# A change to a kernel

A Trainium2 kernel in raw Bass. Each change is traced through the code before it is run; then its result is given, and at the end why.

## The inputs

The reference program's inputs, by name, type and shape:

~~~text
x: float32 [2, 1024, 256]
itok_B_0_7: int32 [2]
itok_B_0_8: int32 [2]
itok_B_0_15: int32 [2]
L0_cond_weight: float32 [8, 256, 256]
L0_cond_bias: float32 [8, 256]
L1_cond_W1: float32 [10, 256, 64]
L1_cond_b1: float32 [10, 64]
L1_cond_W2: float32 [10, 64, 256]
L1_cond_b2: float32 [10, 256]
L1_cond_gamma: float32 [10, 256]
L1_cond_beta: float32 [10, 256]
L2_cond_fc1_w: float32 [1024, 256]
L2_cond_fc1_b: float32 [1024]
L2_cond_fc2_w: float32 [192, 1024]
L2_cond_fc2_b: float32 [192]
L2_cond_experts_w: float32 [16, 64, 1024]
L2_cond_experts_b: float32 [16, 64]
L3_cond_wi: float32 [1024, 256]
L3_cond_wo: float32 [256, 1024]
L3_cond_common_wi_a: float32 [16, 256]
L3_cond_common_wi_b: float32 [1024, 16]
L3_cond_common_wo_a: float32 [16, 1024]
L3_cond_common_wo_b: float32 [256, 16]
L3_cond_experts_wi_a: float32 [8, 16, 256]
L3_cond_experts_wi_b: float32 [8, 1024, 16]
L3_cond_experts_wo_a: float32 [8, 16, 1024]
L3_cond_experts_wo_b: float32 [8, 256, 16]
~~~

## The kernel

This version passes the check below. Parts that the changes do not touch are left out, as marked.

~~~python
from contextlib import ExitStack
import concourse.bass as bass
from concourse import mybir
ALU = mybir.AluOpType
ACT = mybir.ActivationFunctionType
F32 = mybir.dt.float32
F32R = mybir.dt.float32r
I32 = mybir.dt.int32
P = 128
ALPHA = 2.0
LN_EPS = 1e-5
RAW_SLOTS = 5
LOADS_AHEAD = 4
RES_SLOTS = 3
HID_SLOTS = 3
WARM_UP = 8
KEEP_WARM = 9, 5
RANK2 = 32
PHASES = [(2, 0), (2, 1), (3, 0), (2, 2), (3, 1), (2, 3), (3, 2), (3, 3)]
CHUNKS = 8
LAG = 2
def make_plan():
    w0_, fc1_0, fc1_1, fc2_0, fc2_1 = ((0, piece) for piece in ("w0", "fc1_0", "fc1_1", "fc2_0", "fc2_1"))
    plan = [("x_in", 0), ("w_plain", w0_), ("x_in_lo", 0), ("w_hi", w0_), ("w_lo", w0_), ("x_copy", 0), ("x_in", 1),
            ("b0", 0), ("l0", 0), ("x_in_lo", 1), ("x_copy", 1), ("bias", 0), ("w_adapt", 0), ("l0", 1), ("x1", 0), ("x1_hi", 0),
            ("x1_lo", 0), ("l1a", 0), ("x1", 1), ("h1", 0), ("w_plain", fc1_0), ("h1_lo", 0),
            ("l1b", 0), ("w_plain", fc1_1), ("x1_hi", 1), ("w_hi", fc1_0), ("w_lo", fc1_0), ("s", 0), ("ln_in", 0), ("w_hi", fc1_1), ("x1_lo", 1),
            ("w_plain", fc2_0), ("w_plain", fc2_1), ("ln_norm", 0), ("w_lo", fc1_1), ("w_hi", fc2_0), ("w_lo", fc2_0), ("x2_base", 0),
            ("ln_out", 0), ("x2", 0), ("x2_hi", 0), ("x2_lo", 0), ("w_hi", fc2_1), ("w_lo", fc2_1), ("l1a", 1)]
    extra = {}
    def put(at, name, arg):
        extra.setdefault(at, []).append((name, arg))
    def put_front(tile, first):
        for name, at in (("x_in", 0), ("x_in_lo", 0), ("x_copy", 0), ("l0", 2), ("x1", 2), ("x1_hi", 3), ("x1_lo", 4), ("l1a", 5),
                         ("h1", 5), ("h1_lo", 6), ("l1b", 6), ("s", 6), ("ln_in", 7), ("ln_norm", 8), ("x2_base", 8), ("ln_out", 9), ("x2", 10), ("x2_hi", 11),
                         ("x2_lo", 12)):
            put(first + at, name, tile)
    def put_merged(batch, first, step):
        for n, piece in enumerate(("wi_0", "wi_1", "wo_0", "wo_1")):
            put(first + step * n, "w_lora", (batch, piece))
            put(first + step * n + 1, "w_split", (batch, piece))
    for at, name in ((0, "h1"), (0, "h1_lo"), (2, "l1b"), (2, "s"), (3, "ln_in"), (4, "x2_base"), (4, "ln_norm"),
                     (5, "ln_out"), (5, "x2"), (6, "x2_hi"), (7, "x2_lo")):
        put(at, name, 1)
    put(7, "lora_a", 0)
    put(6, "b0", 1)
    put(6, "bias", 1)
    put(9, "lora_b_wi", 0)
    put(10, "lora_b_wo", 0)
    for at, piece in ((7, "wi_0"), (8, "wi_1"), (9, "wo_0"), (10, "wo_1")):
        put(at, "w_turn", (0, piece))
    put_merged(0, 11, 1)
    for at, piece in ((5, "w0"), (18, "fc2_1")):
        put(at, "w_plain", (1, piece))
        put(at, "w_hi", (1, piece))
        put(at + 1, "w_lo", (1, piece))
    put(9, "w_adapt", 1)
    put_front(2, 11)
    put_front(3, 27)
    put(28, "lora_a", 1)
    put(30, "lora_b_wi", 1)
    put(32, "lora_b_wo", 1)
    put_merged(1, 41, 2)
    for ph, (layer, tile) in enumerate(PHASES):
        if layer == 3:
            put(CHUNKS * ph + CHUNKS + LAG, "out", tile)
    total = CHUNKS * len(PHASES)
    for g in range(total + LAG + 2):
        if g < total:
            plan.append(("up", g))
        if 1 <= g <= total:
            plan.append(("hid_lo", g - 1))
        if g >= LAG + 1 and (g - LAG - 1) % CHUNKS == CHUNKS - 1:
            plan.append(("res_lo", (g - LAG - 1) // CHUNKS))
        plan += extra.get(g, [])
        if LAG <= g < total + LAG:
            plan.append(("down", g - LAG))
            if (g - LAG) % CHUNKS == CHUNKS - 1:
                plan.append(("res", (g - LAG) // CHUNKS))
    return plan
PLAN = make_plan()
PAIR_STAGES = ("b0", "bias", "x_in", "w_plain", "l0", "l1a", "l1b", "ln_in", "ln_out", "lora_b_wi", "lora_b_wo",
               "w_turn", "w_lora", "out")
PAIR_NO = {stage: n for n, stage in enumerate(s for s in PLAN if s[0] in PAIR_STAGES)}
HALF_NO = {stage: n for n, stage in enumerate(s for s in PLAN if s[0] in ("x_in", "l0", "l1b", "ln_in", "out"))}
FIRST_UP = PLAN.index(("up", 0))
def make_areas():
    areas, last, count = {}, {}, [0, 0]
    for stage in PAIR_NO:
        early = (stage[0] in ("w_plain", "b0", "bias") or stage == ("l0", 0)) and PLAN.index(stage) < FIRST_UP
        area = 2 * early + count[early] % 2
        count[early] += 1
        areas[stage] = (area, last.get(area))
        last[area] = stage
    return areas
AREAS = make_areas()
GELUS = [g for g in range(CHUNKS * len(PHASES)) if PHASES[g // CHUNKS][0] == 2]
PIECES = [arg for name, arg in PLAN if name in ("w_plain", "w_turn")]
PIECE_NO = {arg: n for n, arg in enumerate(PIECES)}
PLAIN = [arg for name, arg in PLAN if name == "w_plain"]
TURNED = [arg for name, arg in PLAN if name == "w_turn"]
MERGED = [arg for name, arg in PLAN if name == "w_lora"]
SLOT = {arg: RAW_SLOTS - 1 if arg[0] else n % (RAW_SLOTS - 1)
        for batch in range(2) for n, arg in enumerate(a for a in PIECES if a[0] == batch)}
SLOT_BEFORE = {arg: ([a for a in PIECES[:n] if SLOT[a] == SLOT[arg]] or [None])[-1] for n, arg in enumerate(PIECES)}
BY_POOL = [(0, piece) for piece in ("fc1_0", "fc1_1", "fc2_0", "fc2_1")]
BY_DVE = [arg for arg in PLAIN if arg not in BY_POOL]
def build(nc, x, subj_idx, lang_idx, exp_idx, w0, b0, w1, b1, w2, b2, gamma, beta, fc1_w, fc1_b, fc2_w, fc2_b,
          ex_w, ex_b, wi, wo, cwi_a, cwi_b, cwo_a, cwo_b, ewi_a, ewi_b, ewo_a, ewo_b, out):
    B, S, D = x.shape
    F = fc1_w.shape[0]
    A = w1.shape[2]
    SHARED = fc2_w.shape[0]
    R = cwi_a.shape[0]
    K = D // P
    TOKENS = 512
    TILES = B * S // TOKENS
    BLK = TOKENS // P
    HALF = F // 2
    assert K == 2 and F == CHUNKS * P and 2 * A == P and D - SHARED == A and 2 * R == RANK2 and TILES == 4
    PER_BATCH = TILES // B
# ... lines 122 to 124 left out
    with ExitStack() as ctx:
        def sb(name, shape, dt=F32):
            return ctx.enter_context(nc.sbuf_tensor(name, shape, dt))
        def sem(name):
            return ctx.enter_context(nc.semaphore(name))
# ... lines 130 to 146 left out
        bias_raw = [sb(f"bias_raw{b}", [8 + 9 * (b == 0), P]) for b in range(B)]
        bias = sb("bias", [P, 9 + 10 * B])
        idx = sb("idx", [1, 3 * B], I32)
        ident = sb("ident", [P, P])
        mhalf = sb("mhalf", [P, BLK])
        table_warm = sb("table_warm", [P, 1])
        x_tok = sb("x_tok", [P, 2, BLK, D])
        xt = sb("xt", [P, 2, K, TOKENS])
        h1 = sb("h1", [A, TOKENS])
        h1_hi = sb("h1_hi", [P, TOKENS], F32R)
        h1_lo = sb("h1_lo", [A, TOKENS], F32R)
        stats = sb("stats", [P, BLK, 6])
        mv = sb("mv", [P, BLK, 2])
        var_eps = sb("var_eps", [P, BLK])
        rstd = sb("rstd", [P, BLK])
        res = sb("res", [P, RES_SLOTS, K, TOKENS])
        res_hi, res_lo = (sb(f"res_{n}", [P, RES_SLOTS, K, TOKENS], F32R) for n in ("hi", "lo"))
        hid = sb("hid", [P, 2, TOKENS])
        hid_hi, hid_lo = (sb(f"hid_{n}", [P, HID_SLOTS, TOKENS], F32R) for n in ("hi", "lo"))
        out_tok = sb("out_tok", [P, BLK, D])
        pairs = ctx.enter_context(nc.psum_tensor("pairs", [P, 2, 1024], F32))
        hid_ps = ctx.enter_context(nc.psum_tensor("hid_ps", [P, 2, TOKENS], F32))
        acc = ctx.enter_context(nc.psum_tensor("acc", [P, K, TOKENS], F32))
        subj_loaded = sem("subj_loaded")
        idx_loaded = sem("idx_loaded")
        x_loaded = [sem(f"x_loaded{t}") for t in range(TILES)]
        raw_loaded = [sem(f"raw_loaded{r}") for r in range(RAW_SLOTS)]
        bias_loaded = [sem(f"bias_loaded{b}") for b in range(B)]
        b0_loaded = [sem(f"b0_loaded{b}") for b in range(B)]
        rest_loaded = [sem(f"rest_loaded{b}") for b in range(B)]
        adapt_loaded = [sem(f"adapt_loaded{b}") for b in range(B)]
        lora_loaded = [sem(f"lora_loaded{b}") for b in range(B)]
        out_stored = sem("out_stored")
        pair_full = sem("pair_full")
# ... lines 181 to 187 left out
        b0_ready = sem("b0_ready")
        bias_ready = sem("bias_ready")
        plain_hi, plain_lo = sem("plain_hi"), sem("plain_lo")
        plain_copied, pool_lo = sem("plain_copied"), sem("pool_lo")
        adapt_hi, adapt_lo = sem("adapt_hi"), sem("adapt_lo")
        turned = sem("turned")
        summed = sem("summed")
        merged_hi, merged_lo = sem("merged_hi"), sem("merged_lo")
        la_hi, la_lo = sem("la_hi"), sem("la_lo")
        lb_copied = sem("lb_copied")
        lb_hi, lb_lo = sem("lb_hi"), sem("lb_lo")
        x_hi, x_lo = sem("x_hi"), sem("x_lo")
        x_full = sem("x_full")
        x1_full = sem("x1_full")
        x1_hi, x1_lo = sem("x1_hi"), sem("x1_lo")
        h1_full, h1_hi_s, h1_lo_s = sem("h1_full"), sem("h1_hi_s"), sem("h1_lo_s")
        s_full = sem("s_full")
        stat_step = sem("stat_step")
        rstd_ready = sem("rstd_ready")
        norm_ready = sem("norm_ready")
        base_ready = sem("base_ready")
        x2_full, x2_hi, x2_lo = sem("x2_full"), sem("x2_hi"), sem("x2_lo")
        hid_full = sem("hid_full")
        hid_hi_s, hid_lo_s = sem("hid_hi_s"), sem("hid_lo_s")
        res_full = sem("res_full")
        x3_hi, x3_lo = sem("x3_hi"), sem("x3_lo")
        out_copied = sem("out_copied")
        def bias_fc1(j):
            return bias[:, j:j + 1]
        def bias_of(b, what, c=0, n=1):
            first = 9 + 10 * b + {"b1": 0, "b2": 1, "gamma": 3, "beta": 5, "fc2_1": 7, "b0": 8}[what]
            return bias[:, first + c:first + c + n]
        def bias_fc2(b, c):
            return bias[:, 8:9] if c == 0 else bias_of(b, "fc2_1")
        def pair(stage):
            area = AREAS[stage][0]
            if area < 2:
                return pairs[:, area]
            return (hid_ps if area == 2 else acc)[:].rearrange("p a n -> p (a n)")
# ... lines 227 to 229 left out
        LORA_LOADS = 16
        def plain_dest(name):
            if name == "w0":
                return w0_hi[:], w0_lo[:]
            what, n = name.split("_")
            n = int(n)
            if what == "fc1":
                return fc1_hi[:, :, n * HALF:(n + 1) * HALF], fc1_lo[:, :, n * HALF:(n + 1) * HALF]
            return fc2_hi[:, :, n * P:(n + 1) * P], fc2_lo[:, :, n * P:(n + 1) * P]
        def merged_dest(name):
            what, n = name.split("_")
            n = int(n)
            if what == "wi":
                return wi_hi[:, :, n * HALF:(n + 1) * HALF], wi_lo[:, :, n * HALF:(n + 1) * HALF]
            h = CHUNKS // 2
            return wo_hi[:, n * h:(n + 1) * h, :], wo_lo[:, n * h:(n + 1) * h, :]
        def shaped(flat, name):
            if name == "w0":
                return flat[:, 0:K * D].rearrange("p (k n) -> p k n", k=K)
            what = name[:3]
            if what in ("fc1", "wi_"):
                return flat.rearrange("p (k n) -> p k n", k=K)
            if what == "fc2":
                return flat.rearrange("p (j n) -> p j n", j=CHUNKS)
            return flat.rearrange("p (j n) -> p j n", j=CHUNKS // 2)
        def wait_bank(engine, stage, half):
            if half == 0:
                engine.wait_ge(half_full, HALF_NO[stage] + 1)
            else:
                engine.wait_ge(pair_full, PAIR_NO[stage] + 1)
        def wait_plain(pe, piece):
            if piece in BY_POOL:
                pe.wait_ge(pool_lo, BY_POOL.index(piece) + 1)
            else:
                pe.wait_ge(plain_lo, BY_DVE.index(piece) + 1)
        def drained(pe, stage):
            if AREAS[stage][1] is None:
                return
            name, arg = AREAS[stage][1]
            if name == "b0":
                pe.wait_ge(b0_ready, arg + 1)
            elif name == "bias":
                pe.wait_ge(bias_ready, arg + 1)
            elif name == "x_in":
                pe.wait_ge(x_full, K * (arg + 1))
            elif name == "w_plain":
                if arg in BY_POOL:
                    pe.wait_ge(plain_copied, BY_POOL.index(arg) + 1)
                else:
                    pe.wait_ge(plain_lo, BY_DVE.index(arg) + 1)
            elif name == "l0":
                pe.wait_ge(x1_full, K * (arg + 1))
            elif name == "l1a":
                pe.wait_ge(h1_full, arg + 1)
            elif name == "l1b":
                pe.wait_ge(s_full, K * (arg + 1))
            elif name == "ln_in":
                pe.wait_ge(norm_ready, BLK * (arg + 1))
            elif name == "ln_out":
                pe.wait_ge(x2_full, K * (arg + 1))
            elif name == "lora_b_wi":
                pe.wait_ge(lb_lo, 2 * arg + 1)
            elif name == "lora_b_wo":
                pe.wait_ge(lb_lo, 2 * arg + 2)
            elif name == "w_turn":
                pe.wait_ge(turned, TURNED.index(arg) + 1)
            elif name == "w_lora":
                pe.wait_ge(summed, MERGED.index(arg) + 1)
            else:
                pe.wait_ge(out_copied, K * (layer3_before[phase_of[(3, arg)]] + 1))
        def rows_of(table, i, first, rows):
            return rows[first:first + K, :], table[bass.ds(i, 1)].rearrange("a (r p) -> (a r) p", p=P)
        def b0_load(q, subj, b):
            q.dma_start(b0_raw[:, b, :], b0[bass.ds(subj, 1)].rearrange("a (r p) -> (a r) p", p=P)).then_inc(b0_loaded[b], 16)
        def bias_loads_first(q, lang, b):
            done, rows, at = bias_loaded[b], bias_raw[b], 9 * (b == 0)
            for first, table in ((1, b2), (3, gamma), (5, beta)):
                q.dma_start(*rows_of(table, lang, at + first, rows)).then_inc(done, 16)
        def shared_bias_loads(q, done, rows, at):
            if at:
                q.dma_start(rows[0:CHUNKS, :], fc1_b.rearrange("(r p) -> r p", p=P)).then_inc(done, 16)
                q.dma_start(rows[CHUNKS:CHUNKS + 1, :], fc2_b[0:P].rearrange("(r p) -> r p", p=P)).then_inc(done, 16)
            q.dma_start(rows[at + 7:at + 8, 0:SHARED - P],
                        fc2_b[P:SHARED].rearrange("(r p) -> r p", r=1)).then_inc(done, 16)
        def half_row_loads(q, lang, expert, b):
            done, rows, at = rest_loaded[b], bias_raw[b], 9 * (b == 0)
            for half in range(2):
                q.dma_start(rows[at:at + 1, half * A:(half + 1) * A], b1[bass.ds(lang, 1)]).then_inc(done, 16)
            q.dma_start(rows[at + 7:at + 8, SHARED - P:P], ex_b[bass.ds(expert, 1)]).then_inc(done, 16)
        FIRST_LOADS, REST_LOADS = 3, [6, 4]
        def adapt_loads(q, lang, b):
            q.dma_start(w1_raw[:], w1[bass.ds(lang, 1)].rearrange("a (k p) n -> p (a k) n", p=P)).then_inc(adapt_loaded[b], 16)
            for half in range(2):
                q.dma_start(w2_raw[half * A:(half + 1) * A, :],
                            w2[bass.ds(lang, 1)].rearrange("a p n -> (a p) n")).then_inc(adapt_loaded[b], 16)
        def lora_loads(q, b, own, a_wi, a_wo, b_wi, b_wo):
            for rep in range(3):
                r = rep * RANK2 + own * R
                q.dma_start(la_raw[r:r + R, 0:D], a_wi).then_inc(lora_loaded[b], 16)
                q.dma_start(la_raw[r:r + R, D:D + F], a_wo).then_inc(lora_loaded[b], 16)
            q.dma_start(lb_raw[:, own, 0:CHUNKS, :], b_wi.rearrange("(p j) r -> p j r", j=CHUNKS)).then_inc(lora_loaded[b], 16)
            q.dma_start(lb_raw[:, own, CHUNKS:CHUNKS + K, :], b_wo.rearrange("(p j) r -> p j r", j=K)).then_inc(lora_loaded[b], 16)
        def common_lora_loads(q, b):
            lora_loads(q, b, 0, cwi_a, cwo_a, cwi_b, cwo_b)
        block = ctx.enter_context(nc.Block())
        @block.sync
        def _(sp):
            def load_x(t):
                if t >= 2:
                    sp.wait_ge(pair_full, PAIR_NO[("ln_out", t - 2)] + 1)
                sp.dma_start(x_tok[:, t % 2], x_rows[t * TOKENS:(t + 1) * TOKENS, :].rearrange(
                    "(p k) d -> p k d", k=BLK)).then_inc(x_loaded[t], 16)
            def load_piece(n):
                b, name = PIECES[n]
                slot, done = raw[:, SLOT[PIECES[n]]], raw_loaded[SLOT[PIECES[n]]]
                old = SLOT_BEFORE[PIECES[n]]
                if old:
                    sp.wait_ge(pair_full, PAIR_NO[("w_plain", old)] + 1)
                what, _, half = name.partition("_")
                if name == "w0":
# ... lines 350 to 365 left out
            def load_lora(b):
                if b:
                    sp.wait_ge(la_hi, b)
                    sp.wait_ge(la_lo, b)
                    sp.wait_ge(lb_copied, 2 * b)
                common_lora_loads(sp, b)
                for_wi, for_wo, b_wi, b_wo = (t[bass.ds(subj[b], 1)].rearrange("a r d -> (a r) d")
                                              for t in (ewi_a, ewo_a, ewi_b, ewo_b))
                lora_loads(sp, b, 1, for_wi, for_wo, b_wi, b_wo)
# ... lines 375 to 421 left out
        def _(pe):
            mm = nc.tensor.matmul
            def exact(dst, w_hi, w_lo, a_hi, a_lo, start, stop):
                mm(dst, w_hi, a_hi, start=start, stop=False)
                mm(dst, w_hi, a_lo, start=False, stop=False)
                return mm(dst, w_lo, a_hi, start=False, stop=stop)
            def turn(dst, source):
                return nc.tensor.transpose(dst, source, ident[0:source.shape[0], 0:source.shape[0]])
            def keep_busy(bank):
                mm(bank[:, 0:P], ident[:], ident[:], start=True, stop=True)
# ... lines 432 to 434 left out
            for stage in PLAN:
# ... lines 436 to 516 left out
                elif name == "l1b":
# ... lines 518 to 522 left out
                    for c in range(K):
                        last = mm(dst[:, c * TOKENS:(c + 1) * TOKENS], w2_both[0:A, c * P:(c + 1) * P], h1_lo[:],
                                  start=False, stop=True)
                        if c == 0:
                            last.then_inc(half_full, 1)
                    last.then_inc(pair_full, 1)
                elif name == "ln_in":
                    for k in range(K):
                        pe.wait_ge(s_full, K * arg + k + 1)
                        for i in range(BLK):
                            last = turn(dst[:, i * D + k * P:i * D + (k + 1) * P], xt[:, arg % 2, k, i * P:(i + 1) * P])
                            if (k, i) == (K - 1, BLK // 2 - 1):
                                last.then_inc(half_full, 1)
                    last.then_inc(pair_full, 1)
                elif name == "ln_out":
                    if arg == 0:
                        for n in range(KEEP_WARM[0]):
                            keep_busy(dst)
                    for i in range(BLK):
                        pe.wait_ge(norm_ready, BLK * arg + i + 1)
                        for k in range(K):
                            last = turn(dst[:, k * TOKENS + i * P:k * TOKENS + (i + 1) * P],
                                        x_tok[:, arg % 2, i, k * P:(k + 1) * P])
                    last.then_inc(pair_full, 1)
                elif name == "out":
                    for k in range(K):
                        pe.wait_ge(res_full, K * phase_of[(3, arg)] + k + 1)
                        for i in range(BLK):
                            last = turn(dst[:, k * TOKENS + i * P:k * TOKENS + (i + 1) * P],
                                        res[:, arg % RES_SLOTS, k, i * P:(i + 1) * P])
                        if k == 0:
                            last.then_inc(half_full, 1)
                    last.then_inc(pair_full, 1)
                elif name == "up":
                    ph, j = divmod(arg, CHUNKS)
# ... lines 558 to 560 left out
                    if arg == 0:
                        pe.wait_ge(plain_copied, BY_POOL.index((0, "fc2_0")) + 1)
                        for n in range(KEEP_WARM[1]):
                            keep_busy(hid_ps[:, 1])
# ... lines 565 to 568 left out
                    if j % (CHUNKS // 2) == 0:
                        half = j // (CHUNKS // 2)
                        if layer == 2:
                            wait_plain(pe, (0, f"fc1_{half}"))
                        else:
                            pe.wait_ge(merged_lo, MERGED.index((b, f"wi_{half}")) + 1)
                    w_hi, w_lo = (fc1_hi, fc1_lo) if layer == 2 else (wi_hi, wi_lo)
                    for k in range(K):
# ... lines 577 to 583 left out
                elif name == "down":
# ... lines 585 to 587 left out
                    if layer == 2:
                        if j == 0:
                            wait_plain(pe, (0, "fc2_0"))
                            wait_plain(pe, (b, "fc2_1"))
                        w_hi, w_lo = fc2_hi, fc2_lo
                    else:
# ... lines 594 to 606 left out
        def _(act):
            fn = nc.scalar.activation
            act.wait_ge(mhalf_ready, 1)
            fn(table_warm[:], mhalf[:, 0:1], ACT.Gelu)
            for stage in PLAN:
                name, arg = stage
                if name in PAIR_STAGES and name not in ("x_in", "w_plain", "l0", "l1a", "l1b", "ln_in", "ln_out", "w_lora", "out"):
                    source = pair(stage)
                    act.wait_ge(pair_full, PAIR_NO[stage] + 1)
                if name == "b0":
                    fn(bias_of(arg, "b0", 0, K), source[:, 0:K], ACT.Copy).then_inc(b0_ready, 1)
                elif name == "bias":
                    first, n = (0, 17) if arg == 0 else (19, 8)
                    fn(bias[:, first:first + n], source[:, 0:n], ACT.Copy).then_inc(bias_ready, 1)
                elif name == "x_in":
                    s = arg % RES_SLOTS
                    if arg >= RES_SLOTS:
                        act.wait_ge(pair_full, PAIR_NO[("out", arg - RES_SLOTS)] + 1)
                    source = pair(stage)
                    for k in range(K):
                        wait_bank(act, stage, k)
                        fn(res_hi[:, s, k], source[:, k * TOKENS:(k + 1) * TOKENS], ACT.Copy).then_inc(x_hi, 1)
                elif name == "x_copy":
                    source = pair(("x_in", arg))
                    if arg >= 2:
                        act.wait_ge(pair_full, PAIR_NO[("ln_in", arg - 2)] + 1)
                    for k in range(K):
                        act.wait_ge(x_lo, K * arg + k + 1)
                        fn(xt[:, arg % 2, k], source[:, k * TOKENS:(k + 1) * TOKENS], ACT.Copy).then_inc(x_full, 1)
                elif name == "w_hi":
                    b, piece = arg
                    source = pair(("w_plain", arg))
                    act.wait_ge(pair_full, PAIR_NO[("w_plain", arg)] + 1)
                    if piece == "w0" and b:
                        act.wait_ge(pair_full, PAIR_NO[("l0", b * PER_BATCH - 1)] + 1)
                    if piece == "fc2_1" and b:
                        act.wait_ge(down_done, CHUNKS * (phase_of[(2, b * PER_BATCH - 1)] + 1))
                    high = fn(plain_dest(piece)[0], shaped(source, piece), ACT.Copy)
                    if arg in BY_DVE:
                        high.then_inc(plain_hi, 1)
                    else:
                        n = BY_POOL.index(arg)
                        if n >= 2:
                            act.wait_ge(pool_lo, n - 1)
                        fn(merged[:, n % 2], source, ACT.Copy).then_inc(plain_copied, 1)
                elif name == "w_adapt":
                    act.wait_ge(adapt_loaded[arg], 48)
                    if arg:
                        act.wait_ge(pair_full, PAIR_NO[("l1b", arg * PER_BATCH - 1)] + 1)
                    for half in range(2):
                        fn(w1_hi[:, :, half], w1_raw[:], ACT.Copy).then_inc(adapt_hi, 1)
                    fn(w2_both[:], w2_raw[:], ACT.Copy).then_inc(adapt_hi, 1)
                elif name == "x1_hi":
                    s = arg % RES_SLOTS
                    act.wait_ge(pair_full, PAIR_NO[("l0", arg)] + 1)
                    for k in range(K):
                        act.wait_ge(x1_full, K * arg + k + 1)
                        fn(res_hi[:, s, k], res[:, s, k], ACT.Copy).then_inc(x1_hi, 1)
                elif name == "h1":
                    b = arg // PER_BATCH
                    source = pair(("l1a", arg))
                    act.wait_ge(pair_full, PAIR_NO[("l1a", arg)] + 1)
                    if arg:
                        act.wait_ge(pair_full, PAIR_NO[("l1b", arg - 1)] + 1)
                    fn(h1_hi[:], source[:, 0:TOKENS], ACT.Relu, bias=bias_of(b, "b1")).then_inc(h1_hi_s, 1)
                    fn(h1[:], source[0:A, 0:TOKENS], ACT.Relu, bias=bias_of(b, "b1")[0:A]).then_inc(h1_full, 1)
                elif name == "x2_base":
                    act.wait_ge(s_full, K * (arg + 1))
                    for k in range(K):
                        row = res[:, arg % RES_SLOTS, k]
                        fn(row, row, ACT.Identity, bias=bias_of(arg // PER_BATCH, "beta", k)).then_inc(base_ready, 1)
                elif name == "x2_hi":
                    s = arg % RES_SLOTS
                    for k in range(K):
                        act.wait_ge(x2_full, K * arg + k + 1)
                        fn(res_hi[:, s, k], res[:, s, k], ACT.Copy).then_inc(x2_hi, 1)
                elif name == "lora_a":
                    act.wait_ge(lora_loaded[arg], 16 * LORA_LOADS)
                    if arg:
                        act.wait_ge(pair_full, PAIR_NO[("w_lora", (arg - 1, "wo_1"))] + 1)
                    fn(la[:], la_raw[:], ACT.Copy).then_inc(la_hi, 1)
                elif name in ("lora_b_wi", "lora_b_wo"):
                    first, n, at = (0, CHUNKS, 0) if name == "lora_b_wi" else (CHUNKS, K, F)
                    fn(lb[:, at:at + n * P].rearrange("r (p j) -> r j p", j=n),
                       source[0:3 * RANK2, 0:n * P].rearrange("r (j p) -> r j p", j=n), ACT.Copy,
                       scale=ALPHA).then_inc(lb_hi, 1)
                elif name == "w_turn":
                    fn(raw[:, SLOT[arg]], source, ACT.Copy).then_inc(turned, 1)
                elif name == "w_split":
                    b, piece = arg
                    n = MERGED.index(arg)
                    act.wait_ge(summed, n + 1)
                    if b:
                        ph = phase_of[(3, b * PER_BATCH - 1)]
                        used = CHUNKS * ph + CHUNKS // 2 * (int(piece[3:]) + 1)
                        act.wait_ge(up_done if piece[:2] == "wi" else down_done, used)
                    fn(merged_dest(piece)[0], shaped(merged[:, n % 2], piece), ACT.Copy).then_inc(merged_hi, 1)
                elif name == "up":
                    ph, j = divmod(arg, CHUNKS)
                    layer, t = PHASES[ph]
                    act.wait_ge(up_done, arg + 1)
                    if arg >= HID_SLOTS:
                        act.wait_ge(down_done, arg - HID_SLOTS + 1)
                    dst = hid_hi[:, arg % HID_SLOTS]
                    if layer == 2:
                        n = GELUS.index(arg)
                        fn(dst, hid_ps[:, arg % 2], ACT.Gelu, bias=bias_fc1(j)).then_inc(hid_hi_s, 1)
                        if n >= 2:
                            act.wait_ge(hid_lo_s, GELUS[n - 2] + 1)
                        fn(hid[:, n % 2], hid_ps[:, arg % 2], ACT.Gelu, bias=bias_fc1(j)).then_inc(hid_full, 1)
                    else:
                        fn(dst, hid_ps[:, arg % 2], ACT.Relu).then_inc(hid_hi_s, 1)
                elif name == "res":
                    layer, t = PHASES[arg]
                    if layer == 2:
                        act.wait_ge(res_full, K * (arg + 1))
                        fn(res_hi[:, t % RES_SLOTS], res[:, t % RES_SLOTS], ACT.Copy).then_inc(x3_hi, 1)
                elif name == "out":
                    n = layer3_before[phase_of[(3, arg)]]
                    if n:
                        act.wait_ge(out_stored, 16 * K * n)
                    for k in range(K):
                        wait_bank(act, stage, k)
                        fn(out_tok[:, :, k * P:(k + 1) * P],
                           pair(stage)[:, k * TOKENS:(k + 1) * TOKENS].rearrange("p (i d) -> p i d", i=BLK),
                           ACT.Copy).then_inc(out_copied, 1)
        @block.vector
        def _(dve):
            v = nc.vector
            def subtract_high(lo, whole, hi):
                return v.tensor_tensor(lo, whole, hi.bitcast(F32), ALU.subtract)
            for stage in PLAN:
# ... lines 739 to 741 left out
                if name == "w_lo" and arg in BY_DVE:
                    source = pair(("w_plain", arg))
                    dve.wait_ge(plain_hi, BY_DVE.index(arg) + 1)
                    hi, lo = plain_dest(arg[1])
                    subtract_high(lo, shaped(source, arg[1]), hi).then_inc(plain_lo, 1)
                elif name == "x_in_lo":
                    s = arg % RES_SLOTS
                    source = pair(("x_in", arg))
                    for k in range(K):
                        dve.wait_ge(x_hi, K * arg + k + 1)
                        subtract_high(res_lo[:, s, k], source[:, k * TOKENS:(k + 1) * TOKENS], res_hi[:, s, k]).then_inc(x_lo, 1)
                elif name == "x1":
                    b, s = arg // PER_BATCH, arg % RES_SLOTS
                    source = pair(("l0", arg))
                    dve.wait_ge(b0_ready, b + 1)
                    for k in range(K):
                        wait_bank(dve, ("l0", arg), k)
                        dve.wait_ge(x_full, K * arg + k + 1)
                        v.scalar_tensor_tensor(out=res[:, s, k], in0=source[:, k * TOKENS:(k + 1) * TOKENS],
                                               scalar=bias_of(b, "b0", k), in1=xt[:, arg % 2, k], op0=ALU.add,
                                               op1=ALU.add).then_inc(x1_full, 1)
                elif name == "x1_lo":
                    s = arg % RES_SLOTS
                    for k in range(K):
                        dve.wait_ge(x1_hi, K * arg + k + 1)
                        subtract_high(res_lo[:, s, k], res[:, s, k], res_hi[:, s, k]).then_inc(x1_lo, 1)
                elif name == "h1_lo":
                    dve.wait_ge(h1_full, arg + 1)
                    subtract_high(h1_lo[:], h1[:], h1_hi[0:A]).then_inc(h1_lo_s, 1)
                elif name == "s":
                    b, s = arg // PER_BATCH, arg % RES_SLOTS
                    source = pair(("l1b", arg))
                    for k in range(K):
                        wait_bank(dve, ("l1b", arg), k)
                        v.scalar_tensor_tensor(out=xt[:, arg % 2, k], in0=source[:, k * TOKENS:(k + 1) * TOKENS],
                                               scalar=bias_of(b, "b2", k), in1=res[:, s, k], op0=ALU.add,
                                               op1=ALU.add).then_inc(s_full, 1)
                elif name == "ln_in":
                    if arg:
                        dve.wait_ge(rstd_ready, arg)
                    done = (2 * BLK + 1) * arg
                    for i in range(BLK):
                        wait_bank(dve, stage, 2 * i // BLK)
                        v.bn_stats(stats[:, i, :], source[:, i * D:(i + 1) * D]).then_inc(stat_step, 1)
                    dve.wait_ge(stat_step, done + BLK)
                    for i in range(BLK):
                        v.bn_aggr(mv[:, i, :], stats[:, i, :]).then_inc(stat_step, 1)
                    dve.wait_ge(stat_step, done + 2 * BLK)
                    v.tensor_scalar(var_eps[:], mv[:, :, 1], LN_EPS, None, ALU.add).then_inc(stat_step, 1)
                elif name == "ln_norm":
                    dve.wait_ge(rstd_ready, arg + 1)
                    ps = pair(("ln_in", arg))
                    for i in range(BLK):
                        v.tensor_scalar(x_tok[:, arg % 2, i, :], ps[:, i * D:(i + 1) * D], mv[:, i, 0:1],
                                        rstd[:, i:i + 1], ALU.subtract, ALU.mult).then_inc(norm_ready, 1)
                elif name == "x2":
                    s = arg % RES_SLOTS
                    source = pair(("ln_out", arg))
                    dve.wait_ge(pair_full, PAIR_NO[("ln_out", arg)] + 1)
                    for k in range(K):
                        dve.wait_ge(base_ready, K * arg + k + 1)
                        v.scalar_tensor_tensor(out=res[:, s, k], in0=source[:, k * TOKENS:(k + 1) * TOKENS],
                                               scalar=bias_of(arg // PER_BATCH, "gamma", k), in1=res[:, s, k],
                                               op0=ALU.mult, op1=ALU.add).then_inc(x2_full, 1)
                elif name == "x2_lo":
                    s = arg % RES_SLOTS
                    for k in range(K):
                        dve.wait_ge(x2_hi, K * arg + k + 1)
                        subtract_high(res_lo[:, s, k], res[:, s, k], res_hi[:, s, k]).then_inc(x2_lo, 1)
                elif name == "lora_a":
                    dve.wait_ge(la_hi, arg + 1)
                    low = slice(2 * RANK2, 3 * RANK2)
                    subtract_high(la[low], la_raw[low], la[low]).then_inc(la_lo, 1)
                    if arg:
                        dve.wait_ge(pair_full, PAIR_NO[("lora_b_wo", arg - 1)] + 1)
                    for n in range(2):
                        v.tensor_copy(lb_rep[:, :, :, n, :],
                                      lb_raw[:, n].unsqueeze(2).to_broadcast([P, CHUNKS + K, 3, R])).then_inc(lb_copied, 1)
                elif name in ("lora_b_wi", "lora_b_wo"):
                    dve.wait_ge(lb_hi, 2 * arg + (name == "lora_b_wo") + 1)
                    first, n, at = (0, CHUNKS, 0) if name == "lora_b_wi" else (CHUNKS, K, F)
                    view = lb[RANK2:2 * RANK2, at:at + n * P].rearrange("r (p j) -> r j p", j=n)
                    v.scalar_tensor_tensor(out=view, in0=source[RANK2:2 * RANK2, 0:n * P].rearrange("r (j p) -> r j p", j=n),
                                           scalar=ALPHA, in1=view.bitcast(F32), op0=ALU.mult,
                                           op1=ALU.subtract).then_inc(lb_lo, 1)
                elif name == "w_lora":
                    n = MERGED.index(arg)
                    dve.wait_ge(pair_full, PAIR_NO[stage] + 1)
                    dve.wait_ge(turned, TURNED.index((0, arg[1])) + 1)
                    if n >= 2:
                        dve.wait_ge(merged_lo, n - 1)
                    else:
                        dve.wait_ge(pool_lo, len(BY_POOL))
                    v.tensor_tensor(merged[:, n % 2], source, raw[:, SLOT[(0, arg[1])]], ALU.add).then_inc(summed, 1)
                elif name == "hid_lo":
                    s = arg % HID_SLOTS
                    if arg in GELUS:
                        n = GELUS.index(arg)
                        dve.wait_ge(hid_full, n + 1)
                        subtract_high(hid_lo[:, s], hid[:, n % 2], hid_hi[:, s]).then_inc(hid_lo_s, 1)
                    else:
                        dve.wait_ge(hid_hi_s, arg + 1)
                        v.scalar_tensor_tensor(out=hid_lo[:, s], in0=hid_ps[:, arg % 2], scalar=0.0,
                                               in1=hid_hi[:, s].bitcast(F32), op0=ALU.max,
                                               op1=ALU.subtract).then_inc(hid_lo_s, 1)
                elif name == "res":
                    layer, t = PHASES[arg]
                    s, b = t % RES_SLOTS, t // PER_BATCH
                    for c in range(K):
                        if c < K - 1:
                            dve.wait_ge(acc_full, arg + 1)
                        else:
                            dve.wait_ge(down_done, CHUNKS * (arg + 1))
                        if layer == 2:
                            v.scalar_tensor_tensor(out=res[:, s, c], in0=acc[:, c], scalar=bias_fc2(b, c),
# ... lines 857 to 859 left out
                elif name == "res_lo":
                    layer, t = PHASES[arg]
                    if layer == 2:
                        dve.wait_ge(x3_hi, layer2_before[arg] + 1)
                        s = t % RES_SLOTS
                        subtract_high(res_lo[:, s], res[:, s], res_hi[:, s]).then_inc(x3_lo, 1)
        @block.gpsimd
        def _(pool):
            g = nc.gpsimd
            g.memset(ident[:], 0.0).then_inc(ident_zero, 1)
            g.memset(mhalf[:], -0.5).then_inc(mhalf_ready, 1)
            pool.wait_ge(ident_zero, 1)
            g.affine_select(out=ident[:], in_=ident[:], compare_op=ALU.not_equal, fill=1.0, base=0,
                            pattern=[[-1, P]], channel_multiplier=1).then_inc(ident_ready, 1)
            pool.wait_ge(mhalf_ready, 1)
            shared_bias_loads(pool, rest_loaded[0], bias_raw[0], 9)
            pool.wait_ge(idx_loaded, 32)
            lang, expert = (pool.value_load(idx[0:1, n * B:n * B + 1], min_val=0, max_val=table.shape[0] - 1)
                            for n, table in ((1, w1), (2, ex_w)))
            half_row_loads(pool, lang, expert, 0)
            def subtract_high(lo, whole, hi):
                return g.tensor_tensor(lo, whole, hi.bitcast(F32), ALU.subtract)
            for name, arg in PLAN:
                if name == "ln_in":
                    pool.wait_ge(stat_step, (2 * BLK + 1) * (arg + 1))
                    if arg:
                        pool.wait_ge(norm_ready, BLK * arg)
                    g.tensor_tensor(rstd[:], var_eps[:], mhalf[:], ALU.pow).then_inc(rstd_ready, 1)
                elif name == "w_adapt":
                    pool.wait_ge(adapt_hi, 3 * (arg + 1))
                    for half in range(2):
                        last = subtract_high(w1_lo[:, :, half], w1_raw[:], w1_hi[:, :, half])
                    last.then_inc(adapt_lo, 1)
                    pool.wait_ge(adapt_lo, 2 * arg + 1)
                    subtract_high(w2_both[A:2 * A], w2_raw[A:2 * A], w2_both[A:2 * A]).then_inc(adapt_lo, 1)
                    pool.wait_ge(adapt_lo, 2 * (arg + 1))
                elif name == "w_lo" and arg in BY_POOL:
                    n = BY_POOL.index(arg)
                    pool.wait_ge(plain_copied, n + 1)
                    hi, lo = plain_dest(arg[1])
                    subtract_high(lo, shaped(merged[:, n % 2], arg[1]), hi).then_inc(pool_lo, 1)
                elif name == "w_split":
                    n = MERGED.index(arg)
                    pool.wait_ge(merged_hi, n + 1)
                    hi, lo = merged_dest(arg[1])
                    subtract_high(lo, shaped(merged[:, n % 2], arg[1]), hi).then_inc(merged_lo, 1)
_INS = ['x', 'itok_B_0_7', 'itok_B_0_8', 'itok_B_0_15', 'L0_cond_weight', 'L0_cond_bias', 'L1_cond_W1', 'L1_cond_b1',
# ... lines 907 to 910 left out
def kernel(**inputs):
# ... lines 912 to 917 left out
    for name in _INS:
        a = _np.ascontiguousarray(inputs[name])
        arrays[f"in_{name}_dram"] = a
        args.append(nc.dram_tensor(f"in_{name}_dram", a.shape, _mybir.dt.from_np(a.dtype), kind="ExternalInput").ap())
    args.append(nc.dram_tensor("out_0_dram", inputs["x"].shape, _mybir.dt.float32, kind="ExternalOutput").ap())
# ... lines 923 to 926 left out
~~~

## The check

Each version is built for the chip and then run in the instruction-level simulator with its race detector on. The run must end, and the outputs must be finite and agree with the reference within bounds. A version can fail by a data race, a semaphore race, a deadlock, NaN or inf, wrong values, a read of memory that it has not written, or a refusal by the build. The simulator fills memory that was never written with NaN and refuses most reads of bytes that still belong to an earlier tile.

## Change 1, to the kernel above

~~~diff
--- before.py
+++ after.py
@@ -13,7 +13,7 @@
 LOADS_AHEAD = 4
 RES_SLOTS = 3
 HID_SLOTS = 3
-WARM_UP = 8
+WARM_UP = 7
 KEEP_WARM = 9, 5
 RANK2 = 32
 PHASES = [(2, 0), (2, 1), (3, 0), (2, 2), (3, 1), (2, 3), (3, 2), (3, 3)]
@@ -22,10 +22,10 @@
 def make_plan():
     w0_, fc1_0, fc1_1, fc2_0, fc2_1 = ((0, piece) for piece in ("w0", "fc1_0", "fc1_1", "fc2_0", "fc2_1"))
     plan = [("x_in", 0), ("w_plain", w0_), ("x_in_lo", 0), ("w_hi", w0_), ("w_lo", w0_), ("x_copy", 0), ("x_in", 1),
-            ("b0", 0), ("l0", 0), ("x_in_lo", 1), ("x_copy", 1), ("bias", 0), ("w_adapt", 0), ("l0", 1), ("x1", 0), ("x1_hi", 0),
+            ("b0", 0), ("l0", 0), ("x_in_lo", 1), ("x_copy", 1), ("w_adapt", 0), ("l0", 1), ("x1", 0), ("x1_hi", 0), ("bias", 0),
             ("x1_lo", 0), ("l1a", 0), ("x1", 1), ("h1", 0), ("w_plain", fc1_0), ("h1_lo", 0),
             ("l1b", 0), ("w_plain", fc1_1), ("x1_hi", 1), ("w_hi", fc1_0), ("w_lo", fc1_0), ("s", 0), ("ln_in", 0), ("w_hi", fc1_1), ("x1_lo", 1),
-            ("w_plain", fc2_0), ("w_plain", fc2_1), ("ln_norm", 0), ("w_lo", fc1_1), ("w_hi", fc2_0), ("w_lo", fc2_0), ("x2_base", 0),
+            ("w_plain", fc2_0), ("w_plain", fc2_1), ("w_lo", fc1_1), ("w_hi", fc2_0), ("w_lo", fc2_0), ("ln_norm", 0), ("x2_base", 0),
             ("ln_out", 0), ("x2", 0), ("x2_hi", 0), ("x2_lo", 0), ("w_hi", fc2_1), ("w_lo", fc2_1), ("l1a", 1)]
     extra = {}
     def put(at, name, arg):
@@ -39,7 +39,7 @@
         for n, piece in enumerate(("wi_0", "wi_1", "wo_0", "wo_1")):
             put(first + step * n, "w_lora", (batch, piece))
             put(first + step * n + 1, "w_split", (batch, piece))
-    for at, name in ((0, "h1"), (0, "h1_lo"), (2, "l1b"), (2, "s"), (3, "ln_in"), (4, "x2_base"), (4, "ln_norm"),
+    for at, name in ((0, "h1"), (0, "h1_lo"), (2, "l1b"), (2, "s"), (3, "ln_in"), (4, "ln_norm"), (4, "x2_base"),
                      (5, "ln_out"), (5, "x2"), (6, "x2_hi"), (7, "x2_lo")):
         put(at, name, 1)
     put(7, "lora_a", 0)
@@ -159,6 +159,7 @@
         mv = sb("mv", [P, BLK, 2])
         var_eps = sb("var_eps", [P, BLK])
         rstd = sb("rstd", [P, BLK])
+        shift = sb("shift", [P, BLK])
         res = sb("res", [P, RES_SLOTS, K, TOKENS])
         res_hi, res_lo = (sb(f"res_{n}", [P, RES_SLOTS, K, TOKENS], F32R) for n in ("hi", "lo"))
         hid = sb("hid", [P, 2, TOKENS])
@@ -204,7 +205,8 @@
         s_full = sem("s_full")
         stat_step = sem("stat_step")
         rstd_ready = sem("rstd_ready")
-        norm_ready = sem("norm_ready")
+        shift_ready = sem("shift_ready")
+        norm_dve, norm_act = sem("norm_dve"), sem("norm_act")
         base_ready = sem("base_ready")
         x2_full, x2_hi, x2_lo = sem("x2_full"), sem("x2_hi"), sem("x2_lo")
         hid_full = sem("hid_full")
@@ -257,6 +259,11 @@
                 engine.wait_ge(half_full, HALF_NO[stage] + 1)
             else:
                 engine.wait_ge(pair_full, PAIR_NO[stage] + 1)
+        def wait_norm(engine, t, block):
+            half = BLK // 2
+            engine.wait_ge(norm_dve, half * t + min(block + 1, half))
+            if block >= half:
+                engine.wait_ge(norm_act, half * t + block - half + 1)
         def wait_plain(pe, piece):
             if piece in BY_POOL:
                 pe.wait_ge(pool_lo, BY_POOL.index(piece) + 1)
@@ -284,7 +291,7 @@
             elif name == "l1b":
                 pe.wait_ge(s_full, K * (arg + 1))
             elif name == "ln_in":
-                pe.wait_ge(norm_ready, BLK * (arg + 1))
+                wait_norm(pe, arg, BLK - 1)
             elif name == "ln_out":
                 pe.wait_ge(x2_full, K * (arg + 1))
             elif name == "lora_b_wi":
@@ -539,7 +546,7 @@
                         for n in range(KEEP_WARM[0]):
                             keep_busy(dst)
                     for i in range(BLK):
-                        pe.wait_ge(norm_ready, BLK * arg + i + 1)
+                        wait_norm(pe, arg, i)
                         for k in range(K):
                             last = turn(dst[:, k * TOKENS + i * P:k * TOKENS + (i + 1) * P],
                                         x_tok[:, arg % 2, i, k * P:(k + 1) * P])
@@ -670,6 +677,11 @@
                         act.wait_ge(pair_full, PAIR_NO[("l1b", arg - 1)] + 1)
                     fn(h1_hi[:], source[:, 0:TOKENS], ACT.Relu, bias=bias_of(b, "b1")).then_inc(h1_hi_s, 1)
                     fn(h1[:], source[0:A, 0:TOKENS], ACT.Relu, bias=bias_of(b, "b1")[0:A]).then_inc(h1_full, 1)
+                elif name == "ln_norm":
+                    act.wait_ge(shift_ready, arg + 1)
+                    for i in range(BLK // 2, BLK):
+                        fn(x_tok[:, arg % 2, i, :], pair(("ln_in", arg))[:, i * D:(i + 1) * D], ACT.Identity,
+                           bias=shift[:, i:i + 1], scale=rstd[:, i:i + 1]).then_inc(norm_act, 1)
                 elif name == "x2_base":
                     act.wait_ge(s_full, K * (arg + 1))
                     for k in range(K):
@@ -791,9 +803,11 @@
                 elif name == "ln_norm":
                     dve.wait_ge(rstd_ready, arg + 1)
                     ps = pair(("ln_in", arg))
-                    for i in range(BLK):
+                    v.scalar_tensor_tensor(out=shift[:], in0=mv[:, :, 0], scalar=-1.0, in1=rstd[:], op0=ALU.mult,
+                                           op1=ALU.mult).then_inc(shift_ready, 1)
+                    for i in range(BLK // 2):
                         v.tensor_scalar(x_tok[:, arg % 2, i, :], ps[:, i * D:(i + 1) * D], mv[:, i, 0:1],
-                                        rstd[:, i:i + 1], ALU.subtract, ALU.mult).then_inc(norm_ready, 1)
+                                        rstd[:, i:i + 1], ALU.subtract, ALU.mult).then_inc(norm_dve, 1)
                 elif name == "x2":
                     s = arg % RES_SLOTS
                     source = pair(("ln_out", arg))
@@ -883,7 +897,7 @@
                 if name == "ln_in":
                     pool.wait_ge(stat_step, (2 * BLK + 1) * (arg + 1))
                     if arg:
-                        pool.wait_ge(norm_ready, BLK * arg)
+                        wait_norm(pool, arg - 1, BLK - 1)
                     g.tensor_tensor(rstd[:], var_eps[:], mhalf[:], ALU.pow).then_inc(rstd_ready, 1)
                 elif name == "w_adapt":
                     pool.wait_ge(adapt_hi, 3 * (arg + 1))
~~~

### Trace

1. The diff, in order.
   - `WARM_UP` goes from 8 to 7.
   - In the opening plan, `("bias", 0)` moves from before `w_adapt 0` to after `x1_hi 0`.
   - `ln_norm 0` moves behind `w_lo fc1_1`, `w_hi fc2_0` and `w_lo fc2_0`. For tile 1, `ln_norm` and `x2_base` swap.
   - A new SBUF tensor `shift` [P, 4] appears, 16 bytes per partition.
   - `norm_ready` is replaced by `shift_ready`, `norm_dve` and `norm_act`.
   - A helper `wait_norm` is added and used in `drained`, in PE `ln_out` and in Pool `ln_in`.
   - ACT gains an `ln_norm` stage for blocks 2 and 3. DVE computes `shift` and keeps blocks 0 and 1.

2. `WARM_UP`. Its use is in left-out lines, so nothing is decided from it. As printed, it is only a number.

3. `wait_norm` counts, with BLK = 4 and half = 2. For t = 0, blocks 0 to 3 wait for `norm_dve` 1, 2, 2, 2, and blocks 2 and 3 also wait for `norm_act` 1, 2. For t = 1 these are `norm_dve` 3, 4, 4, 4 and `norm_act` 3, 4. For t = 3 the last block waits for 8 and 8. DVE makes two increments per tile and ACT two, so the totals are 8 and 8. Each semaphore has one incrementing engine, so no wait can be met by a mixture.

4. PSUM banks in the split. `ln_in` fills [P, 1024] fp32, two banks. Block i occupies columns 256i to 256i+255, so blocks 0 and 1 lie in the first bank and 2 and 3 in the second. Could DVE and ACT collide? In `ln_norm` DVE reads only the first bank and ACT only the second. DVE's `bn_stats` reads of the second bank precede `stat_step`, then Pool's `rstd_ready`, then `shift_ready`, on which ACT waits. The banks stay apart.

5. `shift` and `rstd`. The first write of `shift` is DVE's, after `dve.wait_ge(rstd_ready, arg + 1)`; ACT reads it after `act.wait_ge(shift_ready, arg + 1)`. `rstd` reaches ACT through the same chain. Could tile 1 overwrite either while ACT still reads tile 0? Pool runs `wait_norm(pool, arg - 1, BLK - 1)`, which for arg = 1 needs `norm_dve` 2 and `norm_act` 2 before it writes `rstd`. DVE's new `shift` waits for that `rstd_ready`. Both reuses are covered. `mv` is read after `bn_aggr` through `stat_step` and `rstd_ready`.

6. Operands and arithmetic. -mean·rstd as bias and rstd as scale give (x − mean)·rstd, the old formula. Both are [P, 1] fp32 SBUF slices, which the Trainium skill's ScalarE page allows as per-partition pointer operands.

7. `x_tok`. ACT writes blocks 2 and 3. PE's earlier reads of that slot are the `x_in` transposes, whose `pair_full` ACT has waited for. PE's `ln_out` waits for `norm_act` before reading them, and `load_x(t)` waits for `ln_out(t - 2)`. PE's reuse of the `ln_in` area waits for 2·arg + 2 on both semaphores. Nothing is left open here.

8. Deadlock around the moved `ln_norm 0`. ACT's preceding `w_hi fc2_0` needs `pool_lo` ≥ 1, from `w_lo fc1_0`, which Pool runs before `ln_in 0`. PE's `fc2_1` area was last `fc1_1`, whose `plain_copied` 2 comes from ACT's earlier `w_hi fc1_1`. DVE reaches `shift` after `rstd_ready` 1, which needs its own `stat_step` 9. For tile 1, at g = 4, ACT waits for DVE, whose preceding `hid_lo 3` needs ACT's earlier `up 3`. No cycle shows.

9. The moved `bias`: areas. The early pair stages were w0→2, b0→3, l0_0→2, bias→3, fc1_0→2, fc1_1→3, fc2_0→2, fc2_1→3. `bias` still falls between `l0 0` and `fc1_0`, so areas are unchanged; only the `PAIR_NO` of `l0 1` and `bias` swap, to 5 and 6. `l0 1` stays on area 0 after `x_in 0`. `l1a 0` stays on area 1 after `x_in 1`.

10. The moved `bias`: who reads what it writes? ACT writes `fn(bias[:, first:first + n], ...)` with columns 0 to 16. ACT's `h1 0` reads column 9 as `bias=bias_of(b, "b1")`. Both are on ACT. Before, ACT's order was bias, `w_adapt 0`, `x1_hi 0`, `h1 0`; now it is `w_adapt 0`, `x1_hi 0`, bias, `h1 0`. With no ACT instruction between bias and `h1 0`, does a wait still separate them?

11. Before the change, `l1a 0` consumed the `res_hi` that `x1_hi 0` wrote after bias in ACT's strict FIFO, so `pair_full` for `l1a 0` came after the bias write and ordered `h1`. Now the inputs of `l1a 0` are `x1_hi 0` (ahead of bias), `x1_lo 0` (DVE, waiting only on `x1_hi`), and the `w_adapt` results (also ahead). Its `drained` waits for `x_full` 4, from `x_copy 1`, again ahead. `act.wait_ge(pair_full, PAIR_NO[("l1a", arg)] + 1)` therefore follows PE's bias transposes, but not ACT's copy of them. `h1` skips its other wait because arg = 0.

12. Is there another wait on `bias_ready`? The printed one is in `drained`, met at `fc1_1`, whose predecessor on area 3 is bias; that stage follows `l1a 0` and `h1 0` in PE's plan. PE's `l1a` lines are left out, so an unseen wait there cannot be excluded. The printed `h1` has none. FIFO issue does not close it: the VectorE page of the Trainium skill reports stale same-engine reads without a semaphore, including a ScalarE accumulator output used as the next op's `scale`, and treats such a read-after-write as needing one. The kernel itself waits in such places, as in `dve.wait_ge(stat_step, done + BLK)` between `bn_stats` and `bn_aggr`.

13. Remaining readers of bias. DVE `s 0` waits for `l1b 0`, which follows `h1 0` on ACT after bias. Batch 1's bias at g = 6 lies far ahead of `h1 2`, with many ACT results consumed between.

14. Weighing. The normalisation split holds. The one fault found is the first `h1` reading the `b1` column of `bias` with no completion wait after the ACT copy that writes it. The race detector should report that pair, unless it takes ACT's queue order as enough or a left-out PE line waits on `bias_ready`. The forecast is a data race.

Verdict before the run: it fails with a data race (chance of passing: 33 in 100).

### Result

The version failed with a data race.

~~~text
RaceCondition: Single-core race (core 0)
READ(bias) without proper synchronization with prior op WRITE(bias) which is Activation instruction #17, but this READ is only synchronized with Activation instructions through #16.
Prior Instruction I-1795 : ACT Activation wait:S[pair_full]>=7 out=[dt.float32@bias_set:[[29, 128], [1, 17]]] in=[dt.float32@acc_set:[[1024, 128], [1, 17]], 0, 1, 0] func=ActivationFunctionType.Copy  update:S[bias_ready]++1
Current Instruction I-1797 : ACT Activation wait:S[pair_full]>=8 out=[dt.float32r@h1_hi_set:[[512, 128], [1, 512]]] in=[dt.float32@pairs_set+1024:[[2048, 128], [1, 512]], dt.float32@bias_set+9:[[29, 128], [1, 1]], 1, 0] func=ActivationFunctionType.Relu  update:S[h1_hi_s]++1
~~~

## Trying a fix

Steps 10 to 12 found it: I-1795 is the `bias` copy (`pair_full` 7), I-1797 the first `h1` (`pair_full` 8), reading column 9. Only completion of ACT instruction #17 is missing; `bias_ready` signals it. Waiting in `h1` keeps the moved stage and covers later readers through `h1`.

~~~diff
--- before.py
+++ after.py
@@ -676,4 +676,5 @@
                     if arg:
                         act.wait_ge(pair_full, PAIR_NO[("l1b", arg - 1)] + 1)
+                    act.wait_ge(bias_ready, b + 1)
                     fn(h1_hi[:], source[:, 0:TOKENS], ACT.Relu, bias=bias_of(b, "b1")).then_inc(h1_hi_s, 1)
                     fn(h1[:], source[0:A, 0:TOKENS], ACT.Relu, bias=bias_of(b, "b1")[0:A]).then_inc(h1_full, 1)
~~~

The wait makes each `h1` follow the completed copy of its batch's biases. The counts are 1, 1, 2, 2, and each copy precedes its wait in ACT's plan, so no cycle arises. The later increment for batch 1 is ordered after the wait for 1. `s` and later readers inherit the order through `h1`. A fault in the split normalisation, hidden until now, remains possible, but its counts and reuses hold on recount. Chance of passing: 90 in 100.

The patched version passed the check.

The pass confirms that the wait on `bias_ready` orders the first `h1` after the bias copy in the simulator; the patched version was not run on a chip. It cures the fault and keeps every part of the change. That `s` inherits the order through `h1` rests on printed lines: DVE's `h1_lo`, which precedes `s`, waits for `h1_full`, and the second `h1` instruction raises it after the new wait.

## Why change 1 failed

The deciding rule is that queue order alone does not order a read after a write on one engine. It comes from the message and agrees with the Trainium skill's VectorE page.

In the passing kernel bias came before `w_adapt 0` and `x1_hi 0`. The `pair_full` of `l1a 0` depended on those later ACT results, so it covered the write.

Harm to a chip from a Copy output read as bias is not run and depends on timing, so it stays unclear.

The trace in hindsight. The forecast was right, by the real cause. Steps 10 and 11 decided it and hold. Steps 12 and 14 left open a `bias_ready` wait in PE's unprinted `l1a` lines, and step 14 whether ACT's queue order suffices; the message settles both against the version. Step 2 decided nothing, since the uses of `WARM_UP` are left out. The trace named no second fault, and the patched version, with one added wait, showed none in the check; the split of the normalisation passed with it, as steps 3 to 7 forecast.

To carry over. When a stage that writes a tile is moved in an engine's order, find its first reader on that same engine and check that a wait before that read still depends on the write's completion, since the old protection may have been an intervening stage's result.
